# A change to a kernel

A Trainium2 kernel in Tile for eight cores. Each change is traced through the code before it is run; then its result is given, and at the end why.

## The inputs

From the reference program:

~~~python
kernel_name = 'mk_cond_resid_d1_seqx_r4_ac04f9'
~~~

The reference program's inputs, by name, type and shape, before any split over the cores:

~~~text
x: bfloat16 [32, 64, 1024]
cond_512: bfloat16 [32, 128]
L0_cond_weights: bfloat16 [4, 64, 64, 3]
L0_cond_biases: bfloat16 [4, 64]
L0_cond_mod_w: bfloat16 [4, 64, 128]
L0_cond_mod_b: bfloat16 [4, 64]
~~~

## The kernel

This version passes the check below.

~~~python
from contextlib import ExitStack
import concourse.bass as bass
from concourse import mybir
from concourse.libnrt import (
    PhysicalAddress,
    get_dma_mask_from_physical,
    logical_to_physical_core_id,
)
F32 = mybir.dt.float32
BF16 = mybir.dt.bfloat16
ACT = mybir.ActivationFunctionType
OP = mybir.AluOpType
E = mybir.EngineType
L = 1024
PAD = 3
EPS = 1e-8 * 64 * 9
CK = [1.0, 6.0, 15.0, 20.0, 15.0, 6.0, 1.0]
CHUNKS = [(256, 256), (512, 256), (768, 256), (0, 256)]
PIECES = [(252, 516), (516, 772), (772, 1024), (0, 252)]
GROUPS = [(1, 3), (3, 6), (6, 8)]
def input_shard_spec():
    ax = ("core_a", "core_b", "hbm")
    return {"x": (ax, None, None), "cond_512": (ax, None)}
def kernel(tc, ins, outs):
    nc = tc.nc
    x, style = ins["x"], ins["cond_512"]
    w, bias = ins["L0_cond_weights"], ins["L0_cond_biases"]
    mw, mb = ins["L0_cond_mod_w"], ins["L0_cond_mod_b"]
    out = outs[0]
    pe, dve, act, pool = nc.tensor, nc.vector, nc.scalar, nc.gpsimd
    H = (slice(0, 64), slice(64, 128))
    with tc.sbuf_pool(name="sb", bufs=1) as sb, tc.psum_pool(name="ps", bufs=1) as ps:
        n_bank, sent = [0], [0]
        def bank(shape, tag):
            n_bank[0] += 1
            return ps.tile(shape, F32, name=f"bk{n_bank[0]}", tag=tag, bufs=1)
        T = lambda shape, dt, name: sb.tile(shape, dt, name=name)
        zero = T([128, 64], BF16, "zero")
        STY = T([4, 128], BF16, "STY")
        MB = T([4, 64], BF16, "MB")
        BI = T([4, 64], BF16, "BI")
        warm = T([128, 1], F32, "warm")
        eps = T([128, 1], F32, "eps")
        mw_sb = T([128, 2, 128], BF16, "mw_sb")
        w_sb = T([128, 4, 192], BF16, "w_sb")
        X = T([128, 2, L], BF16, "X")
        ident = T([128, 128], BF16, "ident")
        I2 = T([128, 64], BF16, "I2")
        CI = T([128, 7, 64], BF16, "CI")
        Y = T([128, 2, L + 2 * PAD], BF16, "Y")
        Ye = T([128, 2, 16], BF16, "Ye")
        Z = T([128, 2, 20], F32, "Z")
        Y2 = T([128, 2, 16], BF16, "Y2")
        Y3 = T([128, 2, 16], F32, "Y3")
        Rcv = [T([128, 7, 2, wd], BF16, f"rcv{j}") for j, (_, wd) in enumerate(CHUNKS)]
        O = [T([128, 2, wd], BF16, f"O{j}") for j, (_, wd) in enumerate(CHUNKS)]
        styT = T([128, 2, 2, 2], BF16, "styT")
        sty8 = styT[:].rearrange("p h a t -> p (h a t)")
        mwT = T([128, 4, 64], BF16, "mwT")
        WT = T([128, 4, 3, 64], BF16, "WT")
        SQ = T([64, 4, 3, 64], BF16, "SQ")
        s2q = T([64, 4, 8], BF16, "s2q")
        s16 = T([128, 4, 4], F32, "s16")
        s_all = T([64, 4, 8], F32, "s_all")
        sq = T([128, 4, 8], F32, "sq")
        dp = T([128, 4, 8], F32, "dp")
        DPOS = {2: 0, 0: 1, 1: 2, 3: 3}
        d16 = lambda l: dp[:, DPOS[l]]
        mbT = T([128, 4], F32, "mbT")
        W1s = T([128, 2, 3, 64], BF16, "W1s")
        B0 = T([128, 2, 3, 64], BF16, "B0")
        V = T([128, 2, 5, 64], BF16, "V")
        W2c = T([128, 9, 64], BF16, "W2c")
        G = T([128, 2, 7, 64], BF16, "G")
        e23 = T([128, 2], F32, "e23")
        dd = T([128, 2], F32, "dd")
        db = T([128, 2], F32, "db")
        eb0 = T([128, 2, 2], F32, "eb0")
        es = T([128, 2, 2], F32, "es")
        eb = T([128, 2, 2], F32, "eb")
        sv = T([64, 8], BF16, "sv")
        v3 = T([64, 8], F32, "v3")
        v3b = T([64, 8], BF16, "v3b")
        bt = T([128, 2], F32, "bt")
        btt = T([128, 2], F32, "btt")
        XB = T([128, 2, L], F32, "XB")
        XE = T([128, 2, 2, 2], F32, "XE")
        XBe = T([128, 2, 2, 5], BF16, "XBe")
        wv = w[:, :, :, :].rearrange("l o c k -> o l (c k)")
        xv = x[:, :, :].rearrange("(t h) c l -> t (h c) l", h=2)
        wk = lambda rows, l, k: w_sb[rows, l - rows.start // 64].rearrange("p (c k) -> p k c", k=3)[:, k]
        flat = lambda ap: ap.rearrange("p a b c -> p (a b c)")
        with ExitStack() as stack:
            stack.enter_context(tc.manual_schedule(engines={E.PE, E.DVE, E.Activation, E.Pool, E.SP}))
            S = bank([128, 256], "S")
            p_mb = S[:, 32:36]
            pdv = S[:, 64:96].rearrange("p (l n) -> p l n", l=4)
            p_b = S[:, 96:104]
            p_b2 = S[:, 104:106]
            E1 = bank([128, 256], "E1")
            psv = E1[:, 0:32].rearrange("p (l n) -> p l n", l=4)
            p_st = E1[:, 32:40].rearrange("p (a h t) -> p a h t", a=2, h=2)
            ez = [b[:, 140:180].rearrange("p (t s n) -> p t s n", t=2, s=2) for b in (S, E1)]
            e3 = [b[:, 180:204].rearrange("p (t s n) -> p t s n", t=2, s=2) for b in (S, E1)]
            e4 = [b[:, 204:208].rearrange("p (s n) -> p s n", s=2) for b in (S, E1)]
            def smm(dst, lhsT, rhs, start=False, stop=True):
                pe.matmul(dst, lhsT, rhs, start=start, stop=stop, skip_group_check=True)
            def mm2(dst, lhsT, rhs, **kw):
                for c in range(2):
                    pe.matmul(dst[H[c]], lhsT, rhs, **kw)
            def fill(dst, n, cols):
                for _ in range(n):
                    mm2(dst[:, 0:cols], zero[:], zero[:, 0:1].to_broadcast([128, cols]), start=True, stop=True)
            dve.memset(zero[:], 0.0)
            dve.memset(eps[:], EPS)
            nc.sync.dma_start(
                out=mw_sb[:], in_=mw[:, :, :].rearrange("l c s -> (l c) s").rearrange("(p a) s -> p a s", a=2)
            )
            nc.scalar.dma_start(out=w_sb[0:64, 2:4], in_=wv[:, 2:4])
            nc.gpsimd.dma_start(out=STY[:], in_=style[:, :])
            nc.gpsimd.dma_start(out=MB[:], in_=mb[:, :])
            w01 = wv[:, 0:2]
            w01 = bass.AP(w01.tensor, w01.offset, [[64 * 192, 2]] + [list(d) for d in w01.ap])
            nc.sync.dma_start(out=w_sb[:, 0:2], in_=w01)
            nc.sync.dma_start(out=X[:, 0], in_=xv[0])
            nc.sync.dma_start(out=BI[:], in_=bias[:, :])
            nc.sync.dma_start(out=X[:, 1], in_=xv[1])
            act.activation(warm[:], zero[:, 0:1], ACT.Sqrt)
            pool.memset(ident[:], 0.0)
            pool.affine_select(
                out=ident[:], in_=ident[:], compare_op=OP.not_equal, fill=1.0,
                base=0, pattern=[[-1, 128]], channel_multiplier=1,
            )
            cc = stack.enter_context(
                tc.collective(
                    replica_groups=[list(range(8))], shared_outs=[r[:] for r in Rcv], sems=7 * (len(CHUNKS) + 1)
                )
            )
            for ap in (Ye[:], Z[:], Y2[:], Y3[:], Y[:, :, 0:PAD], Y[:, :, L + PAD :]):
                pool.memset(ap, 0.0)
            dve.tensor_tensor(I2[:], ident[:, 0:64], ident[:, 64:128], op=OP.add)
            for k in range(7):
                dve.tensor_scalar(CI[:, k], I2[:], CK[k] / 32.0, None, op0=OP.mult)
            fill(bank([128, 512], "E0"), 9, 256)
            p_mw = [bank([128, 128], t) for t in ("b0", "b4")]
            for a in range(2):
                pe.matmul(p_mw[a][:], mw_sb[:, a], ident[:], start=True, stop=True)
            pe.matmul(p_st[:, 0], STY[:], ident[0:4, 0:4], start=True, stop=True)
            pe.matmul(p_st[:, 1], STY[:], ident[0:4, 0:4].rearrange("p (t h) -> p h t", t=2), start=True, stop=True)
            mwv = mwT[:].rearrange("p l c -> p (l c)").rearrange("p (q a) -> p a q", a=2)
            act.copy(mwv[:, 1], p_mw[1][:])
            dve.tensor_copy(mwv[:, 0], p_mw[0][:])
            dve.tensor_copy(styT[:].rearrange("p h a t -> p a h t"), p_st)
            p_w2, p_w3 = bank([128, 3, 64], "b1"), bank([128, 3, 64], "b2")
            p_w01 = bank([128, 2, 3, 64], "b3")
            p_wt = {0: p_w01[:, 0], 1: p_w01[:, 1], 2: p_w2[:], 3: p_w3[:]}
            def w_transpose(l):
                for k in range(3):
                    mm2(p_wt[l][:, k], wk(H[0], l, k), ident[0:64, 0:64], start=True, stop=True)
            w_transpose(2)
            w_transpose(3)
            for i, l in enumerate((2, 3, 1, 0)):
                smm(psv[H[0], l], mwT[:, l], sty8, start=(i == 0), stop=False)
                smm(psv[H[1], l, 0:4], mwT[:, l], sty8[:, 4:8], start=(i == 0), stop=False)
            for c in range(2):
                smm(psv[H[c]], MB[:], ident[0:4, 0:4].unsqueeze(2).to_broadcast([4, 4, 8]))
            act.activation(SQ[:, 2], p_wt[2][0:64], ACT.Square)
            act.activation(s2q[:], psv[0:64], ACT.Square)
            w_transpose(0)
            w_transpose(1)
            act.activation(SQ[:, 0:2], p_w01[0:64], ACT.Square)
            dve.tensor_copy(WT[:, 3], p_wt[3])
            dve.tensor_copy(s16[:], psv[:, :, 0:4])
            dve.tensor_copy(s_all[:], psv[0:64])
            dve.tensor_copy(WT[:, 2], p_wt[2])
            pool.tensor_tensor(SQ[:, 3], WT[0:64, 3], WT[0:64, 3], op=OP.mult)
            pool.tensor_tensor(e23[:], s16[:, 2, 2:4], s16[:, 1, 2:4], op=OP.mult)
            def demod(l):
                i = DPOS[l]
                own = s2q[:, l, 4:8]
                own = bass.AP(own.tensor, own.offset, [list(own.ap[0]), [0, 2], [1, 4]])
                for k in range(3):
                    smm(pdv[H[0], i], SQ[:, l, k], s2q[:, l], start=(l == 2 and k == 0), stop=(k == 2))
                    smm(
                        pdv[H[1], i].rearrange("p (a n) -> p a n", a=2), SQ[:, l, k], own,
                        start=(l == 2 and k == 0), stop=(k == 2),
                    )
            def root(i0, i1):
                act.activation(sq[:, i0:i1], pdv[:, i0:i1], ACT.Sqrt, bias=eps[:])
            def recip(i0, i1):
                dve.reciprocal(dp[:, i0:i1], sq[:, i0:i1])
            demod(2)
            root(0, 1)
            recip(0, 1)
            for t in range(2):
                dve.tensor_scalar(
                    B0[:, t], WT[:, 3], s16[:, 3, t : t + 1], d16(2)[:, t : t + 1], op0=OP.mult, op1=OP.mult
                )
            for t in range(2):
                act.activation(W1s[:, t], p_wt[0], ACT.Copy, scale=s16[:, 0, 2 + t : 3 + t])
            pA = bank([128, 5, 64], "b4")
            pB = bank([128, 4, 64], "E0")
            for i, t in enumerate((2, 0, 1)):
                for up in (0, 1):
                    par = (up + t) % 2
                    Ks = list(range(par, 7, 2))
                    pos = (Ks[0] - t + 2 - up) // 2
                    for c in range(2):
                        pe.matmul(
                            (pA, pB)[up][H[c], pos : pos + len(Ks)], wk(H[up], 1, t), CI[H[up], par:7:2],
                            start=(i == 0), stop=(i == 2), skip_group_check=True,
                        )
            for c in range(2):
                smm(p_mb[H[c]], BI[:], ident[0:4, 0:4])
            demod(0)
            demod(1)
            demod(3)
            root(1, 4)
            dve.tensor_copy(W2c[:, 0:5], pA[:])
            act.copy(W2c[:, 5:9], pB[:])
            dve.tensor_copy(mbT[:], p_mb)
            pool.tensor_scalar(sv[:], s_all[:, 2], mbT[0:64, 1:2], None, op0=OP.mult)
            pV = [bank([128, 5, 64], t) for t in ("b0", "b2")]
            for t3 in range(3):
                for r in range(2):
                    for c in range(2):
                        pe.matmul(
                            pV[r][H[c], t3 : t3 + 3], wk(H[r], 2, t3), B0[H[r], c],
                            start=(t3 == 0), stop=(t3 == 2), skip_group_check=True,
                        )
            def v_evac(s0):
                dve.tensor_scalar(V[:, 0, s0:5:2], pV[0][:, s0:5:2], e23[:, 0:1], None, op0=OP.mult)
                act.activation(V[:, 1, s0:5:2], pV[1][:, s0:5:2], ACT.Copy, scale=e23[:, 1:2])
            v_evac(0)
            v_evac(1)
            recip(1, 4)
            dve.tensor_tensor(dd[:], d16(0)[:, 0:2], d16(1)[:, 0:2], op=OP.mult)
            dve.tensor_scalar(db[:], d16(1)[:, 0:2], mbT[:, 0:1], None, op0=OP.mult)
            def conv1(j, tags):
                c0, c1 = PIECES[j]
                p = [bank([128, 512], t) for t in tags]
                for i, q in enumerate((0, -1, 1)):
                    lo, hi = max(c0, -q), min(c1, L - q)
                    for r in range(2):
                        for c in range(2):
                            pe.matmul(
                                p[r][H[c], lo - c0 : hi - c0], W1s[H[r], c, q + 1], X[H[r], c, lo + q : hi + q],
                                start=(i == 0), stop=(i == 2), skip_group_check=True,
                            )
                return p
            def conv1_out(j, p):
                c0, c1 = PIECES[j]
                src = [p[r][:, 0 : c1 - c0] for r in range(2)]
                dst = [Y[:, r, PAD + c0 : PAD + c1] for r in range(2)]
                dve.tensor_scalar(dst[0], src[0], dd[:, 0:1], db[:, 0:1], op0=OP.mult, op1=OP.add)
                act.activation(dst[1], src[1], ACT.Identity, scale=dd[:, 1:2], bias=db[:, 1:2])
            pc = conv1(0, ("b1", "b3"))
            ec = [p[:, 264:276] for p in pc]
            for i, q in enumerate((0, -1, 1)):
                n, o_ = (6, 0) if q == 0 else (5, (1 - q) // 2)
                for r in range(2):
                    for c in range(2):
                        src = X[H[r], c, o_ + q : o_ + q + n]
                        src = bass.AP(src.tensor, src.offset, [list(src.ap[0]), [1018, 2], [1, n]])
                        smm(
                            ec[r][H[c]].rearrange("p (s n) -> p s n", s=2)[:, :, o_ : o_ + n], W1s[H[r], c, q + 1],
                            src, stop=(i == 2),
                        )
            conv1_out(0, pc)
            pG = [bank([128, 7, 64], t) for t in ("b4", "E0")]
            us = [-2, 0, 2, 4, 6, -1, 1, 3, 5]
            for i, u in enumerate(us):
                s0 = u % 2
                ns = 3 if s0 == 0 else 2
                q0 = (s0 + u - 4) // 2 + 3
                for r in range(2):
                    for c in range(2):
                        pe.matmul(
                            pG[r][H[c], q0 : q0 + ns], W2c[H[r], i], V[H[r], c, s0:5:2],
                            start=(i == 0), stop=(i == 8), skip_group_check=True,
                        )
                if i == 5:
                    for k in range(3):
                        smm(p_b[0:64], WT[0:64, 2, k], sv[:], stop=(k == 2))
            dve.scalar_tensor_tensor(v3[:], p_b[0:64], 2.0, d16(2)[0:64], op0=OP.mult, op1=OP.mult)
            dve.scalar_tensor_tensor(v3b[:], v3[:], mbT[0:64, 2:3], s_all[:, 3], op0=OP.add, op1=OP.mult)
            pc1 = conv1(1, ("b0", "b2"))
            for k in range(3):
                for c in range(2):
                    smm(p_b2[H[c]], WT[0:64, 3, k], v3b[:, 4 * c + 2 : 4 * c + 4], stop=(k == 2))
            dve.tensor_copy(G[:, 0, 0:4], pG[0][:, 0:4])
            act.copy(G[:, 1, 0:4], pG[1][:, 0:4])
            dve.tensor_copy(G[:, 0, 4:7], pG[0][:, 4:7])
            act.copy(G[:, 1, 4:7], pG[1][:, 4:7])
            dve.tensor_tensor(bt[:], p_b2, d16(3)[:, 2:4], op=OP.mult)
            dve.tensor_scalar(btt[:], bt[:], mbT[:, 3:4], None, op0=OP.add)
            def xb(j, t, eng):
                a, b = CHUNKS[j][0], sum(CHUNKS[j])
                if eng is act:
                    act.activation(XB[:, t, a:b], X[:, t, a:b], ACT.Identity, bias=btt[:, t : t + 1])
                else:
                    eng.tensor_scalar(XB[:, t, a:b], X[:, t, a:b], btt[:, t : t + 1], None, op0=OP.add)
            xe_src = X[:].rearrange("p t (a b) -> p t a b", b=2)[:, :, 0:512:511]
            pool.tensor_scalar(XE[:], xe_src, mbT[:, 3:4], None, op0=OP.add)
            for i, l in enumerate((1, 2)):
                pool.tensor_scalar(eb0[:, i], s16[:, l + 1, 0:2], (0.25, 0.125)[i], None, op0=OP.mult)
                pool.tensor_tensor(
                    es[:, i], eb0[:, i], s16[:, 1, 0:2] if i == 0 else d16(2)[:, 0:2], op=OP.mult
                )
                pool.tensor_scalar(eb[:, i], eb0[:, i], mbT[:, l : l + 1], None, op0=OP.mult)
            xb(0, 0, act)
            xb(0, 1, pool)
            conv1_out(1, pc1)
            dve.tensor_scalar(Ye[:, 0, 1:13], ec[0], dd[:, 0:1], db[:, 0:1], op0=OP.mult, op1=OP.add)
            act.activation(Ye[:, 1, 1:13], ec[1], ACT.Identity, scale=dd[:, 1:2], bias=db[:, 1:2])
            def main(j, tags):
                c0, wd = CHUNKS[j]
                p = [bank([128, wd], t) for t in tags]
                for i, q in enumerate((3, 0, 1, 2, 4, 5, 6)):
                    for r in range(2):
                        for c in range(2):
                            pe.matmul(
                                p[r][H[c]], G[H[r], c, q], Y[H[r], c, c0 + q : c0 + q + wd],
                                start=(i == 0), stop=(i == 6),
                            )
                return p
            def finish(j, p, ts=(0, 1)):
                c0, wd = CHUNKS[j]
                lo, hi = (2 if c0 == 0 else 0), (wd - 2 if c0 + wd == L else wd)
                for r in ts:
                    dve.scalar_tensor_tensor(
                        O[j][:, r, lo:hi], p[r][:, lo:hi], d16(3)[:, 2 + r : 3 + r], XB[:, r, c0 + lo : c0 + hi],
                        op0=OP.mult, op1=OP.add,
                    )
            def send(j, t0=0, t1=2):
                sems = cc.sems[7 * sent[0] : 7 * sent[0] + 7]
                sent[0] += 1
                for arm in tc.SwitchCoreId([E.Pool], n=256):
                    rank = arm.logical % 8
                    node = arm.node_id_4
                    phys = [logical_to_physical_core_id(arm.logical - rank + i, node) for i in range(8)]
                    if rank:
                        pa = PhysicalAddress.from_phys(phys[0], node_id=node)
                        cc.remote_dma(
                            Rcv[j][:, rank - 1, t0:t1], O[j][:, t0:t1], remote_sem=sems[rank - 1],
                            pid=pa.pnc, routing_id=pa.rid,
                            dma_engine_mask=get_dma_mask_from_physical(phys[rank], phys[0]),
                        )
                    else:
                        cc.wait_entry_barrier(synchronizes=[Rcv[j][:, :, t0:t1]])
                        for s in range(7):
                            n = get_dma_mask_from_physical(phys[s + 1], phys[0]).bit_count()
                            cc.wait_inc(sems[s], n, acquire=[Rcv[j][:, s, t0:t1]])
            ov = out[:, :, :].rearrange("(q h) c l -> (h c) q l", h=2)
            pid = nc.sync.partition_id()
            def store(j, r0, r1, t0=0, t1=2):
                c0, wd = CHUNKS[j]
                if r0 == 0:
                    dst, src = ov[:, t0:t1, c0 : c0 + wd], O[j][:, t0:t1]
                elif t1 - t0 == 2:
                    dst = ov[:, 2 * r0 : 2 * r1, c0 : c0 + wd]
                    src = Rcv[j][:, r0 - 1 : r1 - 1].rearrange("p r t c -> p (r t) c")
                else:
                    dst = ov[:, 2 * r0 + t0 : 2 * r1 : 2, c0 : c0 + wd]
                    src = Rcv[j][:, r0 - 1 : r1 - 1, t0]
                nc.sync.dma_start(out=dst, in_=src, cond=(pid == 0))
            def scale_edge(dst, src, i, n):
                for r in range(2):
                    for t in range(2):
                        d_ = sides(dst[:, t : t + 1])[H[r], 0]
                        s_, sc, bi = src[r][H[r], t, :, 0:n], es[H[r], i, t : t + 1], eb[H[r], i, t : t + 1]
                        if r:
                            act.activation(d_, s_, ACT.Identity, scale=sc, bias=bi)
                        else:
                            dve.tensor_scalar(d_, s_, sc, bi, op0=OP.mult, op1=OP.add)
            def blur(dst, src4, n, nm):
                a = T([128, 2, 2, n], F32, nm + "a")
                b = T([128, 2, 2, n], F32, nm + "b")
                pool.tensor_tensor(a[:], src4[:, :, :, 1 : 1 + n], src4[:, :, :, 2 : 2 + n], op=OP.add)
                pool.tensor_tensor(b[:], src4[:, :, :, 0:n], src4[:, :, :, 3 : 3 + n], op=OP.add)
                pool.tensor_scalar(flat(a[:]), flat(a[:]), 3.0, None, op0=OP.mult)
                pool.tensor_tensor(dst, a[:], b[:], op=OP.add)
            sides = lambda ap: ap.rearrange("p t (s e) -> p t s e", s=2)
            p0 = main(0, ("b4", "E0"))
            for r in range(2):
                for k, o_, n, a in ((0, 0, 5, 1), (2, 0, 5, 0), (1, 1, 4, 1)):
                    pe.matmul(
                        ez[r][H[r], :, :, o_ : o_ + 2 * n - 1 : 2], wk(H[r], 1, k), sides(Ye[:])[H[r], :, :, a : a + n],
                        start=(r == 1 and k == 0), stop=(k == 1), skip_group_check=True,
                    )
            xb(1, 0, act)
            xb(1, 1, act)
            for t in range(2):
                finish(0, p0, (t,))
                send(0, t, t + 1)
            p1 = main(1, ("b1", "b3"))
            pc = conv1(2, ("b0", "b2"))
            scale_edge(Z[:, :, 1:19], ez, 0, 9)
            finish(1, p1)
            blur(sides(Y2[:, :, 1:15]), sides(Z[:]), 7, "b2")
            send(1)
            conv1_out(2, pc)
            pc = conv1(3, ("b4", "E0"))
            conv1_out(3, pc)
            for r in range(2):
                for k in range(3):
                    pe.matmul(
                        e3[r][H[r]], WT[H[r], 2, k], sides(Y2[:])[H[r], :, :, k : k + 6],
                        start=False, stop=(k == 2), skip_group_check=True,
                    )
            p2 = main(2, ("b0", "b2"))
            scale_edge(Y3[:, :, 2:14], e3, 1, 6)
            xb(2, 0, act)
            xb(2, 1, act)
            blur(XBe[:], sides(Y3[:]), 5, "b3")
            p3 = main(3, ("b1", "b3"))
            finish(2, p2)
            xb(3, 0, act)
            xb(3, 1, act)
            for k in range(3):
                for r in range(2):
                    for c in range(2):
                        pe.matmul(
                            e4[r][H[c]], WT[H[r], 3, k], XBe[H[r], c, :, k : k + 3 : 2],
                            start=(r == 1 and k == 0), stop=(k == 2), skip_group_check=True,
                        )
            def edge_out(sd, j, a):
                for r in range(2):
                    dve.scalar_tensor_tensor(
                        O[j][:, r, a : a + 2], e4[r][:, sd], d16(3)[:, 2 + r : 3 + r], XE[:, r, sd],
                        op0=OP.mult, op1=OP.add,
                    )
            edge_out(1, 2, 254)
            send(2)
            edge_out(0, 3, 0)
            finish(3, p3)
            send(3)
            own = {(1, 0): 1, (2, 0): 2, (2, 1): 3}
            store(0, 0, 1)
            for t in range(2):
                for g in ((1, 3), (3, 6), (6, 8)) if t == 0 else ((1, 4), (4, 8)):
                    store(0, *g, t, t + 1)
            for j in range(1, len(CHUNKS)):
                for i, g in enumerate(GROUPS):
                    if (j, i) in own:
                        store(own[j, i], 0, 1)
                    store(j, *g)
~~~

## The check

Each version is built for the chip and then run in the instruction-level simulator with its race detector on. The run must end, and the outputs must be finite and agree with the reference within bounds. A version can fail by a data race, a semaphore race, a deadlock, NaN or inf, wrong values, a read of memory that it has not written, or a refusal by the build. The simulator fills memory that was never written with NaN and refuses most reads of bytes that still belong to an earlier tile. Tile gives a tile its slot at its first write; tiles of one tag take their slots in the order in which the code first writes them, while other ready work may be reordered; a deadlock over slots is found when the kernel is built.

## Change 1, to the kernel above

~~~diff
--- before.py
+++ after.py
@@ -117,8 +117,6 @@
                 out=mw_sb[:], in_=mw[:, :, :].rearrange("l c s -> (l c) s").rearrange("(p a) s -> p a s", a=2)
             )
             nc.scalar.dma_start(out=w_sb[0:64, 2:4], in_=wv[:, 2:4])
-            nc.gpsimd.dma_start(out=STY[:], in_=style[:, :])
-            nc.gpsimd.dma_start(out=MB[:], in_=mb[:, :])
             w01 = wv[:, 0:2]
             w01 = bass.AP(w01.tensor, w01.offset, [[64 * 192, 2]] + [list(d) for d in w01.ap])
             nc.sync.dma_start(out=w_sb[:, 0:2], in_=w01)
@@ -131,9 +129,11 @@
                 out=ident[:], in_=ident[:], compare_op=OP.not_equal, fill=1.0,
                 base=0, pattern=[[-1, 128]], channel_multiplier=1,
             )
+            nc.gpsimd.dma_start(out=STY[:], in_=style[:, :])
+            nc.gpsimd.dma_start(out=MB[:], in_=mb[:, :])
             cc = stack.enter_context(
                 tc.collective(
-                    replica_groups=[list(range(8))], shared_outs=[r[:] for r in Rcv], sems=7 * (len(CHUNKS) + 1)
+                    replica_groups=[list(range(8))], shared_outs=[r[:] for r in Rcv], sems=7 * (len(CHUNKS) + 1) + 1
                 )
             )
             for ap in (Ye[:], Z[:], Y2[:], Y3[:], Y[:, :, 0:PAD], Y[:, :, L + PAD :]):
@@ -255,7 +255,7 @@
                 dve.tensor_scalar(dst[0], src[0], dd[:, 0:1], db[:, 0:1], op0=OP.mult, op1=OP.add)
                 act.activation(dst[1], src[1], ACT.Identity, scale=dd[:, 1:2], bias=db[:, 1:2])
             pc = conv1(0, ("b1", "b3"))
-            ec = [p[:, 264:276] for p in pc]
+            ec = [E1[:, 64 + 12 * r : 76 + 12 * r] for r in range(2)]
             for i, q in enumerate((0, -1, 1)):
                 n, o_ = (6, 0) if q == 0 else (5, (1 - q) // 2)
                 for r in range(2):
@@ -266,6 +266,10 @@
                             ec[r][H[c]].rearrange("p (s n) -> p s n", s=2)[:, :, o_ : o_ + n], W1s[H[r], c, q + 1],
                             src, stop=(i == 2),
                         )
+            for k in range(3):
+                smm(p_b[0:64], WT[0:64, 2, k], sv[:], stop=(k == 2))
+            dve.scalar_tensor_tensor(v3[:], p_b[0:64], 2.0, d16(2)[0:64], op0=OP.mult, op1=OP.mult)
+            dve.scalar_tensor_tensor(v3b[:], v3[:], mbT[0:64, 2:3], s_all[:, 3], op0=OP.add, op1=OP.mult)
             conv1_out(0, pc)
             pG = [bank([128, 7, 64], t) for t in ("b4", "E0")]
             us = [-2, 0, 2, 4, 6, -1, 1, 3, 5]
@@ -281,19 +285,17 @@
                         )
                 if i == 5:
                     for k in range(3):
-                        smm(p_b[0:64], WT[0:64, 2, k], sv[:], stop=(k == 2))
-            dve.scalar_tensor_tensor(v3[:], p_b[0:64], 2.0, d16(2)[0:64], op0=OP.mult, op1=OP.mult)
-            dve.scalar_tensor_tensor(v3b[:], v3[:], mbT[0:64, 2:3], s_all[:, 3], op0=OP.add, op1=OP.mult)
+                        for c in range(2):
+                            smm(p_b2[H[c]], WT[0:64, 3, k], v3b[:, 4 * c + 2 : 4 * c + 4], stop=(k == 2))
+            dve.tensor_tensor(bt[:], p_b2, d16(3)[:, 2:4], op=OP.mult)
+            dve.tensor_scalar(btt[:], bt[:], mbT[:, 3:4], None, op0=OP.add)
             pc1 = conv1(1, ("b0", "b2"))
-            for k in range(3):
-                for c in range(2):
-                    smm(p_b2[H[c]], WT[0:64, 3, k], v3b[:, 4 * c + 2 : 4 * c + 4], stop=(k == 2))
             dve.tensor_copy(G[:, 0, 0:4], pG[0][:, 0:4])
             act.copy(G[:, 1, 0:4], pG[1][:, 0:4])
             dve.tensor_copy(G[:, 0, 4:7], pG[0][:, 4:7])
             act.copy(G[:, 1, 4:7], pG[1][:, 4:7])
-            dve.tensor_tensor(bt[:], p_b2, d16(3)[:, 2:4], op=OP.mult)
-            dve.tensor_scalar(btt[:], bt[:], mbT[:, 3:4], None, op0=OP.add)
+            dve.tensor_scalar(Ye[:, 0, 1:13], ec[0], dd[:, 0:1], db[:, 0:1], op0=OP.mult, op1=OP.add)
+            act.activation(Ye[:, 1, 1:13], ec[1], ACT.Identity, scale=dd[:, 1:2], bias=db[:, 1:2])
             def xb(j, t, eng):
                 a, b = CHUNKS[j][0], sum(CHUNKS[j])
                 if eng is act:
@@ -311,8 +313,6 @@
             xb(0, 0, act)
             xb(0, 1, pool)
             conv1_out(1, pc1)
-            dve.tensor_scalar(Ye[:, 0, 1:13], ec[0], dd[:, 0:1], db[:, 0:1], op0=OP.mult, op1=OP.add)
-            act.activation(Ye[:, 1, 1:13], ec[1], ACT.Identity, scale=dd[:, 1:2], bias=db[:, 1:2])
             def main(j, tags):
                 c0, wd = CHUNKS[j]
                 p = [bank([128, wd], t) for t in tags]
@@ -332,7 +332,7 @@
                         O[j][:, r, lo:hi], p[r][:, lo:hi], d16(3)[:, 2 + r : 3 + r], XB[:, r, c0 + lo : c0 + hi],
                         op0=OP.mult, op1=OP.add,
                     )
-            def send(j, t0=0, t1=2):
+            def send(j, t0=0, t1=2, last=False):
                 sems = cc.sems[7 * sent[0] : 7 * sent[0] + 7]
                 sent[0] += 1
                 for arm in tc.SwitchCoreId([E.Pool], n=256):
@@ -340,12 +340,18 @@
                     node = arm.node_id_4
                     phys = [logical_to_physical_core_id(arm.logical - rank + i, node) for i in range(8)]
                     if rank:
+                        mask = get_dma_mask_from_physical(phys[rank], phys[0])
                         pa = PhysicalAddress.from_phys(phys[0], node_id=node)
                         cc.remote_dma(
                             Rcv[j][:, rank - 1, t0:t1], O[j][:, t0:t1], remote_sem=sems[rank - 1],
                             pid=pa.pnc, routing_id=pa.rid,
-                            dma_engine_mask=get_dma_mask_from_physical(phys[rank], phys[0]),
-                        )
+                            dma_engine_mask=mask, local_sem=cc.sems[-1],
+                        )
+                        if last:
+                            cc.wait_inc(
+                                cc.sems[-1], sent[0] * mask.bit_count(),
+                                acquire_for_writing=[o[:] for o in O], block_collective=True,
+                            )
                     else:
                         cc.wait_entry_barrier(synchronizes=[Rcv[j][:, :, t0:t1]])
                         for s in range(7):
@@ -381,7 +387,7 @@
                 pool.tensor_scalar(flat(a[:]), flat(a[:]), 3.0, None, op0=OP.mult)
                 pool.tensor_tensor(dst, a[:], b[:], op=OP.add)
             sides = lambda ap: ap.rearrange("p t (s e) -> p t s e", s=2)
-            p0 = main(0, ("b4", "E0"))
+            p0 = main(0, ("b1", "b3"))
             for r in range(2):
                 for k, o_, n, a in ((0, 0, 5, 1), (2, 0, 5, 0), (1, 1, 4, 1)):
                     pe.matmul(
@@ -393,14 +399,14 @@
             for t in range(2):
                 finish(0, p0, (t,))
                 send(0, t, t + 1)
-            p1 = main(1, ("b1", "b3"))
+            p1 = main(1, ("b4", "E0"))
             pc = conv1(2, ("b0", "b2"))
             scale_edge(Z[:, :, 1:19], ez, 0, 9)
             finish(1, p1)
             blur(sides(Y2[:, :, 1:15]), sides(Z[:]), 7, "b2")
             send(1)
             conv1_out(2, pc)
-            pc = conv1(3, ("b4", "E0"))
+            pc = conv1(3, ("b1", "b3"))
             conv1_out(3, pc)
             for r in range(2):
                 for k in range(3):
@@ -413,7 +419,7 @@
             xb(2, 0, act)
             xb(2, 1, act)
             blur(XBe[:], sides(Y3[:]), 5, "b3")
-            p3 = main(3, ("b1", "b3"))
+            p3 = main(3, ("b4", "E0"))
             finish(2, p2)
             xb(3, 0, act)
             xb(3, 1, act)
@@ -434,7 +440,7 @@
             send(2)
             edge_out(0, 3, 0)
             finish(3, p3)
-            send(3)
+            send(3, last=True)
             own = {(1, 0): 1, (2, 0): 2, (2, 1): 3}
             store(0, 0, 1)
             for t in range(2):
~~~

### Trace

1. The diff, hunk by hunk.
 - The Pool loads of `STY` and `MB` move behind the building of `ident`.
 - `sems` grows from 35 to 36.
 - `ec` moves from columns 264:276 of the two `conv1(0)` banks (tags b1 and b3) to `E1[:, 64:76]` and `E1[:, 76:88]`.
 - The `p_b` matmuls, `v3` and `v3b` move ahead of `conv1_out(0, pc)`.
 - The `p_b2` matmuls move to `i == 5` of the `pG` loop; `bt` and `btt` follow that loop.
 - The two `Ye` writes move up behind the `G` copies.
 - `send` gains `last`, `local_sem=cc.sems[-1]` and a final `wait_inc`.
 - Tags: `main(0)` takes b1/b3, `main(1)` b4/E0, `conv1(3)` b1/b3, `main(3)` b4/E0.

2. The `STY` and `MB` loads. The first reader of `STY` is `pe.matmul(p_st[:, 0], STY[:], ident[0:4, 0:4], ...)`, and `MB` is read after that. Both loads still stand before those readers. `ident` does not read either tile, so Pool waits on nothing new. Closed.

3. Columns of `ec` in E1. `E1` is [128, 256]; `psv` has 0:32, `p_st` 32:40, `ez` 140:180, `e3` 180:204 and `e4` 204:208. Columns 64:88 are used by nobody else, and 256 fp32 is within one bank.

4. Written-bits of `ec`. Do its matmuls, all with `start=False`, begin on clear bits? The last start in E1 before them is the `psv` loop at `i == 0`, on `H[0]` and on `H[1]`. The Trainium skill's PSUM page states that `first_mm` clears the bits of the whole bank in the quadrants written, so 64:88 is clear on all 128 partitions. Later `psv` matmuls set bits only in columns 0:32.
 The first trip, `q=0`, has `n=6, o_=0` and covers 12 columns: an overwrite. `q=-1` has `n=5, o_=1` and adds on 1..5 of each side; `q=1` adds on 0..4. The sums are right as far as the flags go.

5. Concurrency of those writes. The loop is `for r in range(2): for c in range(2):` with operands `W1s[H[r], c, q + 1]` and `X[H[r], c, ...]`, and output `ec[r][H[c]]`.
 - r=0, c=0: contraction rows 0..63, output partitions 0..63, E1 columns 64:76.
 - r=0, c=1: rows 0..63, partitions 64..127, the same columns.
 - r=1, c=0: rows 64..127, partitions 0..63, E1 columns 76:88.
 - r=1, c=1: rows 64..127, partitions 64..127, columns 76:88.
 So row tile 0 and row tile 64 write quadrants 0 and 1 of one bank, and again quadrants 2 and 3. Before the change `ec[0]` lay in `p[0]` and `ec[1]` in `p[1]`, which are different banks.

6. Does anything order r=0, c=0 against r=1, c=0? Both are on PE, and their columns are disjoint. The skill's TensorE page says that matmuls in different row groups run at the same time in the array, starting about 4 ns apart, although they start and end in program order. The PSUM page says that different row tiles cannot access one bank at the same time, that software must synchronise them, and that a collision was measured between two such writes in one bank and quadrant. Between the two stands only r=0, c=1, which is no wait. Under Tile, two PE instructions on one bank get queue order alone, and that does not cover different row tiles. Nothing in the printed lines adds a semaphore. The pattern repeats on all three trips of `i`, with 10 or 12 columns per matmul.

7. Is it a pattern that occurs elsewhere in this kernel, which would make it harmless? `pA`/`pB` choose the bank by `up`, the row half. `pV[r]`, `pG[r]`, `conv1`'s `p[r]` and `main`'s `p[r]` choose it by `r`. `ez`, `e3` and `e4` take S for r=0 and E1 for r=1. `p_w01` and the other weight transposes use `H[0]` only. `demod`, `p_b` and `p_b2` use rows 0:64 into S. Only the new `ec` puts both row halves into one bank back to back. The suspicion stands.

8. The moved bias chain. `p_b` needs `sv` (Pool, earlier) and `WT[:, 2]`; its columns 96:104 of S were cleared by the start of `demod(2)`. `v3b` on DVE precedes `conv1_out(0)` and waits only on PE work issued before it. At `i == 5`, `p_b2` waits on `v3b`, which waits on nothing later on PE. The last five DVE lines keep this direction, so there is no cycle.

9. Slots. `main(0)` on b1/b3 waits for `conv1_out(0)`, earlier on DVE and ACT; `ec` no longer holds those banks. `main(1)` on b4/E0 waits for the `G` copies. `conv1(3)` on b1/b3 waits for `finish(0, p0, (t,))`, which DVE has before `finish(1)`. `main(3)` on b4/E0 waits for `finish(1, p1)`. Every waited reader is issued earlier and needs no later matmul. No deadlock.

10. `Ye`. Both writes follow the `ec` matmuls and precede the `ez` matmuls that read `sides(Ye[:])`. Their E1 reads on DVE and ACT are of different engines in one bank, which Tile serialises. The start of `ez` at r=1 clears bits only and comes after them in data dependence.

11. Semaphores. There are five sends: slices 0:7 up to 28:35, so `cc.sems[-1]` is index 35 and is shared with none of them. On the last send `sent[0]` is 5, so the wait asks for all five DMAs' `mask.bit_count()`. The full total cannot be met early by some of the DMAs if each adds the bit count, as the receiver's `n` for the remote semaphore assumes. How the builder treats `block_collective` is not printed.

12. Weighing. The buffers, bits, slots and order of the rest close. The one fault is certain in the code: adjacent matmuls of row tiles 0 and 64 write the same bank and quadrants of E1, unordered, at the first trip of the `ec` loop, well before any send. The forecast is a PSUM bank conflict, reported as a race; wrong sums in the edge columns would be the alternative form.

Verdict before the run: it fails with a data race (chance of passing: 10 in 100).

### Result

The version failed with a data race.

~~~text
concourse.bass_interp.WorkerRaceCondition: Worker process crashed during simulation: 1 (exit code 1), 2 (exit code 1), 3 (exit code 1), 4 (exit code 1), 5 (exit code 1), 6 (exit code 1), 7 (exit code 1), 8 (exit code 1)
Worker 1 raised bass_rust.PsumBankConflict: PSUM bank conflict (core 0): PE WRITE(bk2_157) and the earlier PE WRITE(bk2_157) both use PSUM bank 1, partitions 0-31, and nothing orders them: the earlier instruction is PE instruction #238 and engine PE is only synchronized with PE instructions through #124. PSUM collision: two Tensor Engine matmuls from different row tiles (stationary operands at SBUF partitions 0 and 64, tiling mode 64x64) write the same PSUM bank quadrant (partitions 0-63 and 0-63) without ordering. The PE array runs different row tiles of one tiling mode concurrently; on trn2  [cut]
Prior Instruction I-350 :  PE Matmult out=[dt.float32@bk2_157_set+64:[[256, 64], [1, 12]]] in=[dt.bfloat16@X_108_set:[[2048, 64], [1018, 2], [1, 6]], dt.bfloat16@W1s_135_set+64:[[384, 64], [1, 64]]] start_tensor_calc=False stop_tensor_calc=False tile_size=(64, 64) tile_position=(0, 0) ldweights=False  layer=timed_kernel
Current Instruction I-352 :  PE Matmult out=[dt.float32@bk2_157_set+76:[[256, 64], [1, 12]]] in=[dt.bfloat16@X_108_set+131072:[[2048, 64], [1018, 2], [1, 6]], dt.bfloat16@W1s_135_set+24640:[[384, 64], [1, 64]]] start_tensor_calc=False stop_tensor_calc=False tile_size=(64, 64) tile_position=(64, 0) ldweights=False  layer=timed_kernel
Prior Instruction Traceback:
File "kernel.py", line 265, in kernel
smm(
File "kernel.py", line 107, in smm
pe.matmul(dst, lhsT, rhs, start=start, stop=stop, skip_group_check=True)
~~~

## Trying a fix

Steps 5 and 6 found this. In the message, `+64` is `ec[0]` (I-350, stationary operand at partition 0), `+76` is `ec[1]` (I-352, partition 64), both in `bk2_157`, which is `E1`. The repair gives each row half its own bank: `S` and `E1`.

~~~diff
--- before.py
+++ after.py
@@ -256,5 +256,5 @@
                 act.activation(dst[1], src[1], ACT.Identity, scale=dd[:, 1:2], bias=db[:, 1:2])
             pc = conv1(0, ("b1", "b3"))
-            ec = [E1[:, 64 + 12 * r : 76 + 12 * r] for r in range(2)]
+            ec = [b[:, 108:120] for b in (S, E1)]
             for i, q in enumerate((0, -1, 1)):
                 n, o_ = (6, 0) if q == 0 else (5, (1 - q) // 2)
~~~

Columns 108:120 are free in both banks, and earlier starts left their bits clear. Other writes to `S` contract from partition 0, like `ec[0]`, and the later edge matmuls already use `S` for r=0 and `E1` for r=1. Neither bank frees a slot, so no slot wait is added. The main risk is a fault hidden until now, in the final blocking wait or the count on `cc.sems[-1]`; the bias chain and slots look sound. Chance of passing: 82 in 100.

The patched version passed the check.

The run confirms the one-line patch and, with it, the final wait on `cc.sems[-1]` that the forecast feared; the patched version was not run on a chip. The patch cures the fault: the two row halves now write different banks. It gives up only having both parts of `ec` in `E1`, and no other printed place needs mending. The moved loads, bias chain and tags were not tested alone.

## Why change 1 failed

The rule is on the Trainium skill's PSUM and TensorE pages: different row tiles run concurrently and must not write one bank at once without a wait. Disjoint columns do not help. Before the change `ec` lay in the two `conv1(0)` banks, b1 and b3, one per r. A chip would fail too: the PSUM page measured error 1004 for such writes at four or more fp32 columns per matmul, and these write 10 or 12.

The trace in hindsight. The forecast was right, and steps 5 and 6 decided it. Step 7 holds; its list leaves out, among others, `p_mb` and the `MB[:]` matmuls, which contract 4 rows from partition 0. Step 8's "The last five DVE lines" does not say which lines it means; the bias chain has four DVE lines, `v3`, `v3b`, `bt` and `btt`. Step 12's "adjacent matmuls" is inexact: as step 6 says, the r=0, c=1 matmul stands between the two that share quadrants. Step 11 left `block_collective` open as unprinted; that wait runs on Pool and holds the collective's later sends, signals and waits. The patched version keeps it, with the moved loads, bias chain and tags, and passes.

To carry over. When matmul outputs are moved between PSUM tiles, check for each bank and quadrant that matmuls of different row tiles of one tiling mode (here 64x64, with operands starting at SBUF partitions 0 and 64) do not both write it with no wait or explicit drain between them, even in disjoint columns and even with another matmul in between.
